# A change to a kernel

A Trainium2 kernel in Tile. Each change is traced through the code before it is run; then its result is given, and at the end why.

## The inputs

From the reference program:

~~~python
kernel_name = 'mk_gnn_resnorm_d1_gnn_r8_bc10ac'
def setup_inputs(seed: int=0):
    np.random.seed(seed)
    _w = jnp.asarray
    def _rec_inputs():
        import jax
        import jax.numpy as jnp
        _gk = jax.random.key(seed)
        x = -0.0008691 + 1 * jax.random.normal(jax.random.fold_in(_gk, 1), (6250, 128), jnp.float32)
        src = jax.random.randint(jax.random.fold_in(_gk, 2), (100000,), 0, 6250, jnp.int32)
        dst = jax.random.randint(jax.random.fold_in(_gk, 3), (100000,), 0, 6250, jnp.int32)
        _o = jnp.argsort(dst, stable=True)
        src = src[_o]
        dst = dst[_o]
        edge_type_2 = jax.random.randint(jax.random.fold_in(_gk, 12), (100000,), 0, 2, jnp.int32)
        return (x, src, dst, edge_type_2)
    x, src, dst, edge_type_2 = _rec_inputs()
    def _L0_gnn_setup():
        import jax, jax.numpy as jnp
        import numpy as np
        IN_DIM = 128
        OUT_DIM = 128
        N_NODES = 1250
        N_EDGES = 80000
        key = jax.random.key(seed)
        ks = jax.random.split(key, 9)
        X = jax.random.normal(ks[0], (N_NODES, IN_DIM), dtype=jnp.float32)
        edge_index = jax.random.randint(ks[1], (2, N_EDGES), 0, N_NODES, dtype=jnp.int64)
        edge_types = jax.random.randint(ks[2], (N_EDGES,), 0, 2, dtype=jnp.int64)
        s = 1.0 / np.sqrt(IN_DIM)
        W_data = jax.random.uniform(ks[3], (OUT_DIM, IN_DIM), minval=-s, maxval=s, dtype=jnp.float32)
        b_data = jax.random.uniform(ks[4], (OUT_DIM,), minval=-s, maxval=s, dtype=jnp.float32)
        W_control = jax.random.uniform(ks[5], (OUT_DIM, IN_DIM), minval=-s, maxval=s, dtype=jnp.float32)
        b_control = jax.random.uniform(ks[6], (OUT_DIM,), minval=-s, maxval=s, dtype=jnp.float32)
        W_self = jax.random.uniform(ks[7], (OUT_DIM, IN_DIM), minval=-s, maxval=s, dtype=jnp.float32)
        b_self = jax.random.uniform(ks[8], (OUT_DIM,), minval=-s, maxval=s, dtype=jnp.float32)
        return {'X': X, 'edge_index': edge_index, 'edge_types': edge_types, 'W_data': W_data, 'b_data': b_data, 'W_control': W_control, 'b_control': b_control, 'W_self': W_self, 'b_self': b_self}
    _L0_gnn_all = _L0_gnn_setup()
    _L0_gnn_in = {k: v for k, v in _L0_gnn_all.items() if k in ('W_data', 'b_data', 'W_control', 'b_control', 'W_self', 'b_self')}
    del _L0_gnn_all
    return {'x': x, 'src': src, 'dst': dst, 'edge_type_2': edge_type_2, 'L0_gnn_W_data': _L0_gnn_in['W_data'], 'L0_gnn_b_data': _L0_gnn_in['b_data'], 'L0_gnn_W_control': _L0_gnn_in['W_control'], 'L0_gnn_b_control': _L0_gnn_in['b_control'], 'L0_gnn_W_self': _L0_gnn_in['W_self'], 'L0_gnn_b_self': _L0_gnn_in['b_self']}
~~~

## The kernel

This version passes the check below. Parts that the changes do not touch are left out, as marked.

~~~python
from contextlib import ExitStack
from math import prod
import concourse.bass as bass
import concourse.tile as tile
from concourse import mybir
from concourse.bass import ds
from concourse.masks import make_identity
from concourse._compat import with_exitstack
F32 = mybir.dt.float32
BF16 = mybir.dt.bfloat16
I32 = mybir.dt.int32
AF = mybir.ActivationFunctionType
ALU = mybir.AluOpType
AX = mybir.AxisListType
SP = mybir.EngineType.SP
ACT = mybir.EngineType.Activation
PSUM = bass.MemoryType.PSUM
DRAM = bass.MemoryType.DRAM
P = 128
D = 128
D3 = 3 * D
N = 6250
E = 100000
NB = 49
NP = NB * P
EPS = 1e-05
BAD = 1e6
WN = 160
KT = 21
WIN = KT * P
GROUPS = [1, 2] + [4] * 8
NW = sum(GROUPS)
R = 32
W4 = WN - P
NT = 2 * NB
NS = 25
LIST = 64
EL = 6
BASE = 128.0
NGB = -(-(N - NW * WN) // P)
GT = [-(-(min(P, N - NW * WN - P * i) * 17) // P) + 1 for i in range(NGB)]
NBD = -(-(NW + NGB) // 16) * 16
RH = 4
RL = E // (125 * RH)
class Buf:
    def __init__(self, plan, pool, shape, dtype, name, bufs=1, room=None):
        self.pool, self.shape, self.dtype, self.name, self.bufs, self.room = (
            pool, shape, dtype, name, bufs, room)
        plan.rings.setdefault(name, []).append(self)
        self.users, self.keys, self.tile = [], {}, None
    @property
    def t(self):
        if self.tile is None:
            if self.room is None:
                self.tile = self.pool.tile(self.shape, self.dtype, name=self.name, bufs=self.bufs)
            else:
                p, *dims = self.shape
                t = self.pool.tile([p, self.room], self.dtype, name=self.name, bufs=self.bufs)
                names = "abcd"[: len(dims)]
                sizes = dict(zip(names, dims))
                self.tile = t[:, : prod(dims)].rearrange(
                    f"p ({' '.join(names)}) -> p {' '.join(names)}", **sizes)
        return self.tile
class Op:
    __slots__ = ("alts", "due", "lat", "deps", "after", "left", "ready", "start", "end", "out",
                 "index", "engine")
    def __init__(self, alts, due, lat):
        self.alts, self.due, self.lat = alts, due, lat
        self.deps, self.after, self.out = [], [], []
class Plan:
    SEM = 0.12
    OTHER = 0.5
    def __init__(self):
        self.ops, self.rings = [], {}
    def add(self, engine, dur, fn, due, r=(), w=(), lat=0.0):
        alts = engine if isinstance(engine, list) else [(engine, dur, fn)]
        op = Op(alts, due, lat)
        op.index = len(self.ops)
        self.ops.append(op)
        deps = set()
        for items, writes in ((r, False), (w, True)):
            for item in items:
                b, key = item if isinstance(item, tuple) else (item, None)
                for k, (ws, rs) in b.keys.items():
                    if key is None or k is None or k == key:
                        deps.update(ws)
                        if writes:
                            deps.update(rs)
                if writes and key is None:
                    b.keys = {}
                ws, rs = b.keys.setdefault(key, ([], []))
                if writes:
                    b.keys[key] = ([op], [])
                else:
                    rs.append(op)
                if not b.users or b.users[-1] is not op:
                    b.users.append(op)
        deps.discard(op)
        op.deps = list(deps)
        return op
    def since(self, op, engine):
        return op.ready + (0.0 if op.alts[0][0] == engine else self.OTHER)
    def run(self):
# ... lines 104 to 123 left out
        def offer(op):
            for e, _, _ in op.alts:
                lists.setdefault(e, []).append(op)
                free.setdefault(e, 0.0)
# ... lines 128 to 132 left out
        while len(order) < n:
# ... lines 134 to 144 left out
            if best is None:
                raise ValueError(self.stuck())
            t0, _, e, op = best
            dur, fn = next((d, f) for a, d, f in op.alts if a == e)
            op.start, op.end, op.engine = t0, t0 + dur, e
            free[e] = op.end
            for a, _, _ in op.alts:
                lists[a].remove(op)
            order.append((t0, len(order), op, fn))
            for o in op.out:
                if op in o.deps:
                    same = op.lat == 0 and all(a == e for a, _, _ in o.alts)
                    o.ready = max(o.ready, op.end + (0.0 if same else op.lat + self.SEM))
                    o.left -= 1
                if op in o.after:
                    o.ready = max(o.ready, op.start)
                    o.left -= 1
                if not o.left:
# ... lines 163 to 169 left out
        done = lambda o: o.left == -1 or hasattr(o, "start")
# ... lines 171 to 181 left out
def split(n, parts):
    return [n // parts + (i < n % parts) for i in range(parts)]
@with_exitstack
def kernel_body(ctx, tc, x, xt, edges, w, bias, out):
    nc = tc.nc
    const = ctx.enter_context(tc.tile_pool(name="const", bufs=1))
    total = const.tile([1, 1], I32, name="total")
    with ExitStack() as main:
        sums_over_windows(main, tc, x, xt, edges, w, bias, out, total)
    matched = nc.values_load(total[0:1, 0:1])
    with tc.If(matched != E), ExitStack() as rest:
        sums_over_all(rest, tc, x, xt, edges, w, bias, out)
def dve(cols, rate=1.04):
    return 0.07 + cols * rate / 1000
def act(cols):
    return 0.055 + cols / 1200
def sums_over_windows(ctx, tc, x, xt, edges, w, bias, out, total):
    nc = tc.nc
    V, A, G, T, S = nc.vector, nc.scalar, nc.gpsimd, nc.tensor, nc.sync
    dram = ctx.enter_context(tc.tile_pool(name="dram", bufs=1, space=DRAM))
    const = ctx.enter_context(tc.tile_pool(name="consts", bufs=1))
    work = ctx.enter_context(tc.tile_pool(name="work", bufs=2))
    ps = ctx.enter_context(tc.tile_pool(name="ps", bufs=1, space=PSUM))
    ctx.enter_context(tc.manual_schedule())
    plan = Plan()
    add = plan.add
    table = dram.tile([NT * P, D3], BF16, name="table")
    packed = dram.tile([len(GROUPS), 2, P, NT], BF16, name="packed")
    def B(pool, shape, dtype, name, bufs=1, room=None):
        return Buf(plan, pool, shape, dtype, name, bufs, room)
    def C(shape, dtype, name):
        return Buf(plan, const, shape, dtype, name, 1)
    T0 = 36.0
    TW = 13.0
    LAT = 0.15
    r0 = C([125, RH, 1], I32, "r0")
    add("SP", 0.1, lambda: S.dma_start(
        r0.t, edges.rearrange("(p h k) c -> p h (k c)", p=125, h=RH)[:, :, 1:2]), -10.0, w=[r0],
        lat=4.0)
    w_sb = C([D, D3], F32, "w_sb")
    b1 = C([1, D3], F32, "b1")
    add("ACT", 0.1, lambda: A.dma_start(w_sb.t, w), 0.0, [], [w_sb], lat=2.5)
    add("ACT", 0.1, lambda: A.dma_start(b1.t, bias), 0.0, [], [b1], lat=2.5)
    iota_f = C([P, P], F32, "iota_f")
    add("POOL", 0.4, lambda: G.iota(iota_f.t, pattern=[[1, P]], base=0, channel_multiplier=0,
                                    allow_small_or_imprecise_dtypes=True), 0.0, w=[iota_f])
    pid = C([P, 1], F32, "pid")
    add("POOL", 0.2, lambda: G.iota(pid.t, pattern=[[0, 1]], base=0, channel_multiplier=1,
                                    allow_small_or_imprecise_dtypes=True), 0.0, w=[pid])
    def vec(due, cols, fn, r, w, rate=1.04):
        return add("DVE", dve(cols, rate), fn, due, r, w)
    bound_f = C([P, NBD], F32, "bound_f")
# ... lines 234 to 253 left out
    iota1_b = C([P, WN], BF16, "iota1_b")
# ... lines 255 to 279 left out
    vec(1.5, P, lambda: V.tensor_scalar_mul(minus.t, ident.t, -1.0), [ident], [minus])
    wbase = C([P, NW], I32, "wbase")
    add("POOL", 0.2, lambda: G.iota(wbase.t, pattern=[[WN, NW]], base=-1, channel_multiplier=0),
        0.3, w=[wbase])
    one3 = C([P, P], BF16, "one3")
    vec(0.3, P, lambda: V.memset(one3.t, 0.0), [], [one3], 0.3)
    for i in range(3):
        vec(0.3, P, lambda i=i: V.memset(one3.t[R * i : R * i + 1, :], 1.0), [], [one3], 0.3)
    counts = C([P, len(GROUPS) + NGB], F32, "counts")
    low = lambda: B(ps, [P, 512], F32, "vt", 1)
    begun = C([125, RH, NBD], F32, "begun")
    r0f = C([125, RH], F32, "r0f")
    vec(0.3, 1, lambda: V.tensor_copy(r0f.t, r0.t[:, :, 0]), [r0], [r0f])
    sh0 = [125, RH, NBD]
    vec(0.3, RH * NBD, lambda: V.tensor_tensor(
        begun.t, bound_f.t[:125, None, :].to_broadcast(sh0), r0f.t[:, :, None].to_broadcast(sh0),
        op=ALU.is_gt), [r0f, bound_f], [begun])
    row_ps = low()
    def count_rows():
        for h in range(RH):
            T.matmul(row_ps.t[:NBD, 0:1], begun.t[:, h, :], ones.t[:125], start=h == 0,
                     stop=h == RH - 1)
# ... lines 302 to 311 left out
        in_offset=bass.IndirectOffsetOnAxis(ap=row_i.t[:, 0:1], axis=0)),
# ... lines 313 to 329 left out
    for a, b, top in tops:
        vec(0.9, b - a, lambda a=a, b=b, top=top: V.tensor_scalar_min(
            first.t[:, a:b], first_ps.t[:1, a:b], float(top)), [first_ps], [(first, a)])
    def load_edges(b, n, out_, due, buf, key, engine):
        def fn():
            eng, typ = (S, SP) if engine == "SP" else (A, ACT)
            if b:
                at = nc.values_load(
                    first.t[0:1, b : b + 1], engines=(typ,), min_val=0, max_val=E - n,
                    skip_runtime_bounds_check_because="it counts edges and is held to E - n")
                src = edges[ds(at, n), :]
            else:
                src = edges[:n, :]
            eng.dma_start(out_(), src.rearrange("(p k) c -> p k c", k=n // P))
        add(engine, 1.0 if b else 0.1, fn, due, [first] if b else [], [(buf, key)], lat=2.0)
    left = C([1, D3], F32, "left")
    mid = C([1, D3], BF16, "mid")
    brows = C([P, D3], BF16, "brows")
    vec(0.2, D3, lambda: V.memset(brows.t, 0.0), [], [brows], 0.3)
    add("ACT", 0.4, lambda: A.copy(brows.t[:1], b1.t), 0.5, [b1], [brows])
    vec(0.5, D3, lambda: V.tensor_sub(left.t, b1.t, brows.t[:1]), [b1, brows], [left])
    add("ACT", 0.4, lambda: A.copy(mid.t, left.t), 0.5, [left], [mid])
    vec(0.5, D3, lambda: V.tensor_sub(brows.t[2 * R : 2 * R + 1], left.t, mid.t), [left, mid],
        [(brows, 2)])
    add("ACT", 0.4, lambda: A.copy(brows.t[R : R + 1], mid.t), 0.6, [mid], [(brows, 1)])
    evict = lambda o, src, cols, due, r, w, lat=0.0: add(
        [("ACT", act(cols), lambda: A.copy(o(), src())),
         ("DVE", dve(cols), lambda: V.tensor_copy(o(), src()))], None, None, due, r, w, lat)
    copy = lambda o, src, cols, due, r, w: add(
        [("ACT", 0.1 + cols / 1000, lambda: A.copy(o(), src())),
         ("DVE", 0.11 + cols * 0.00104, lambda: V.tensor_copy(o(), src()))], None, None, due, r, w)
    m3 = C([P, NT, D3], BF16, "m3")
    tv = table.rearrange("(b p) c -> p b c", p=P)
    table_b = Buf(plan, None, None, None, "table_b")
    packed_b = Buf(plan, None, None, None, "packed_b")
    CH = 4
    XC = 4 * WN
    MS = 1.3
    DQ = 10
    chunks = {}
    m3_key = lambda g: [(m3, (min(g, NS - 1), i)) for i in range(3)]
    for q in range(NS):
        bs = range(2 * q, min(2 * q + 2, NB))
        nb = len(bs)
        c = 2 * q // CH
        due = 4.0 + MS * q
        if c not in chunks:
            n = min(CH, NB - c * CH) * P
            chunks[c] = xa = B(work, [D, n], F32, "xc", 3, XC)
            e = ("ACT", A) if c % 2 else ("SP", S)
            add(e[0], 0.1, lambda xa=xa, c=c, n=n, e=e: e[1].dma_start(
                xa.t, xt[:, c * CH * P : c * CH * P + n]), due - 4, [], [xa], lat=3.0)
        xa = chunks[c]
        mp = B(ps, [P, 512], F32, "g", 3)
        for i, b in enumerate(bs):
            def product(i=i, b=b, c=c, xa=xa, mp=mp, q=q):
                o = mp.t[:, 256 * i : 256 * i + 256]
                at = (b - c * CH) * P
                T.matmul(o, xa.t[:, at : at + P], w_sb.t[:, : 2 * D], start=i == 0, stop=False,
                         skip_group_check=True)
                T.matmul(o, one3.t, brows.t[:, : 2 * D], start=False, stop=q < DQ,
                         skip_group_check=True)
            add("PE", 0.58, product, due, [xa, w_sb, one3, brows], [mp])
        ts = slice(4 * q, 4 * q + 2 * nb)
        n = 2 * nb * D
        pv3 = lambda mp=mp, nb=nb: mp.t[:, : 2 * nb * D].rearrange("p (t f) -> p t f", f=D)
        mv3 = lambda i, ts=ts: m3.t[:, ts, i * D : (i + 1) * D]
        if q < DQ:
# ... lines 398 to 400 left out
            add("DVE", dve(n), lambda pv3=pv3, mv3=mv3, r1=r1: V.tensor_sub(r1.t, pv3(), mv3(0)),
                due + 1.2, [mp, (m3, (q, 0))], [r1])
            add("ACT", act(n), lambda mv3=mv3, r1=r1: A.copy(mv3(1), r1.t), due + 1.8, [r1],
                [(m3, (q, 1))])
            add("DVE", dve(n), lambda mv3=mv3, r1=r1: V.tensor_sub(mv3(2), r1.t, mv3(1)),
                due + 2.4, [r1, (m3, (q, 1))], [(m3, (q, 2))])
        for i in range(3 if q >= DQ else 0):
            d = due + 0.6 + 1.2 * i
            evict(lambda mv3=mv3, i=i: mv3(i), pv3, n, d, [mp], [(m3, (q, i))])
            if i < 2:
                def less_(mp=mp, ts=ts, i=i, nb=nb):
                    for h in range(nb):
                        T.matmul(mp.t[:, 256 * h : 256 * h + 256], minus.t,
                                 m3.t[:, ts.start + 2 * h : ts.start + 2 * h + 2,
                                      i * D : (i + 1) * D],
                                 start=False, stop=i == 1, skip_group_check=True)
                add("PE", 0.11 * nb, less_, d + 0.6, [minus, (m3, (q, i))], [mp])
        e = ("ACT", A) if q % 2 else ("SP", S)
        add(e[0], 0.1, lambda ts=ts, e=e: e[1].dma_start(tv[:, ts, :], m3.t[:, ts, :]), due + 8,
            m3_key(q), [(table_b, q)], lat=3.5)
    def own(o, lhs, n):
        qs = [(j, min(R, n - R * j)) for j in range(-(-n // R))]
        for j, m in qs:
            T.matmul(o(j, m), lhs(j, m), w_sb.t[:, 2 * D :], start=False, stop=False,
                     skip_group_check=True)
        for j, m in qs:
            T.matmul(o(j, m), one3.t[:, :m], brows.t[:, 2 * D :], start=False, stop=False,
                     skip_group_check=True)
    def close(tag, n0, step, rows, sums_a, block, due):
        nw = len(sums_a)
        nb = nw + bool(block)
        m0 = rows
        xr = B(work, [P, nb, D], F32, "xr" + tag, 2, (5 if tag == "" else 1) * D)
        h = xr
        pick = lambda ap: ap[n0 : n0 + nw * step, :].rearrange("(b p) f -> p b f", p=step)[:m0]
        late = m3_key(6)
        add("SP", 0.1, lambda: S.dma_start(xr.t[:m0, :nw, :], pick(x)), due - 20, late,
            [(xr, ("x", k)) for k in range(nw)], lat=2.5)
        mb = R * len(block)
        if block:
            xb = B(work, [D, len(block), W4], F32, "xb", 2, 4 * W4)
            for j, (at, _) in enumerate(block):
                add("SP", 0.1, lambda at=at, j=j: S.dma_start(
                    xr.t[R * j : R * j + R, nw, :], x[at : at + R, :]), due - 20, late,
                    [(xr, ("x", nw + j))], lat=2.5)
                add("SP", 0.1, lambda at=at, j=j: S.dma_start(
                    xb.t[:, j, :], xt[:, at : at + R]), due - 20, late, [(xb, j)], lat=2.5)
            f = low()
            def mms():
                o = lambda j, m: f.t[R * j : R * j + R, :D]
                for j, (_, bs) in enumerate(block):
                    T.matmul(o(j, R), fold.t, bs.t, start=True, stop=False, skip_group_check=True)
                own(o, lambda j, m: xb.t[:, j, :], mb)
            add("PE", 0.6, mms, due, [xb, w_sb, one3, brows, fold] + [b for _, b in block], [f])
        mv = B(work, [P, nb, 2], F32, "mv" + tag, 2, 10)
        for k in range(nb):
            if k < nw:
                a, da = sums_a[k]
                m = m0
                s = B(work, [P, D], F32, "s", 3)
                add("ACT", act(D), lambda a=a, s=s, m=m: A.copy(s.t[:m], a.t[:m, 0:D]), da, [a],
                    [s])
                for c in (1, 2):
                    vec(da, D, lambda a=a, s=s, c=c, m=m: V.tensor_add(
                        s.t[:m], s.t[:m], a.t[:m, c * D : (c + 1) * D]), [a, s], [s])
                keys = [("x", k)]
                got, src = s, lambda s=s, m=m: s.t[:m]
            else:
                da, m = due + 1, mb
                keys = [("x", nw + j) for j in range(len(block))]
                got, src = f, lambda f=f, m=m: f.t[:m, :D]
            vec(da, D, lambda src=src, k=k, m=m: V.scalar_tensor_tensor(
                h.t[:m, k, :], src(), 0.0, xr.t[:m, k, :], op0=ALU.max, op1=ALU.add),
                [got] + [(xr, key) for key in keys], [(h, ("a", k))] + [(h, key) for key in keys])
            st = B(work, [P, 6], F32, "st", 4)
            add("DVE", 0.2, lambda k=k, st=st, m=m: V.bn_stats(st.t[:m], h.t[:m, k, :]), da + 1,
                [(h, ("a", k))], [st])
            add("DVE", 0.1, lambda k=k, st=st, m=m: V.bn_aggr(mv.t[:m, k, :], st.t[:m]), da + 1,
                [st], [(mv, k)])
        v, s0, rr, q, rstd, nm = (B(work, [P, nb], F32, k + tag, 2, 5)
                                  for k in ("v", "s0", "rr", "q", "rstd", "nm"))
        due2 = due + 2
        parts = [(slice(0, nb), m0)] if not block or mb == m0 else [
            (slice(0, nw), m0), (slice(nw, nb), mb)]
        for c, m in parts:
            small = lambda fn, r, w, e="DVE", d=.07: add(e, d, fn, due2, r, w)
            key = c.start
            small(lambda c=c, m=m: V.tensor_scalar_add(v.t[:m, c], mv.t[:m, c, 1], EPS), [mv],
# ... lines 489 to 515 left out
        for j, (at, _) in enumerate(block):
# ... lines 517 to 519 left out
    def ranks(gi, w0, nw, when, step, engines):
# ... lines 521 to 529 left out
        fl = lambda b: b.t.rearrange("p k w d -> p (k w) d")
        f2 = lambda b: b.t.rearrange("p k w -> p (k w)")[:, :, None].to_broadcast([P, n, 2])
        F = lambda name, dt=F32: B(work, [P, KT, nw], dt, name, 1, rm)
        F2 = lambda name: B(work, [P, KT, nw, 2], BF16, name, 1, 2 * rm)
        rel, lows, inside, far, u, pay = (F(k) for k in ("rel", "low", "inside", "far", "u", "pay"))
        cb, lo = F("cb", I32), F("lo", I32)
# ... lines 536 to 570 left out
        for ci in range(4):
            hot, k0, k1 = hots[ci], ks[ci], ks[ci + 1]
            for k in range(k0, k1):
                due = when + 2 + step * k
                vec(due - (2.0 if k else 0.5), nw * NT, lambda k=k, hot=hot, k0=k0: V.tensor_tensor(
# ... lines 576 to 579 left out
                    [st1, iota1_b], [(hot, k)], 0.52)
                def mm(wt, k, start, stop, hot=hot, k0=k0):
                    m = hot.t[:, k - k0].rearrange("p w c -> p (w c)")
                    for j in range(4):
                        T.matmul(acc.t[R * j : R * j + R, : nw * NT], wt.t[:, R * j : R * j + R],
                                 m, start=start, stop=stop, skip_group_check=True)
# ... lines 586 to 607 left out
            for i, f in enumerate((lo1, to1)):
# ... lines 609 to 611 left out
                vec(dc, m * R, lambda tf=tf: tf(V), [hr, f], [(two, i)], 0.52)
            def scatter(k0=k0, k1=k1, two=two, hot=hot):
                for k in range(k0, k1):
                    for i in range(nw):
                        q = 64 * (i % 2)
                        T.matmul(vv()[q : q + 64, i // 2, :],
                                 two.t[:, (k - k0) * nw + i].rearrange("p f r -> p (f r)"),
                                 hot.t[:, k - k0, i, :], start=k == 0 and i < 2, stop=k == KT - 1,
                                 skip_group_check=True)
# ... lines 621 to 625 left out
        def take():
            if both:
                A.copy(vs.t[:, :both], vv()[:, :both])
            if both < nh:
                A.copy(vs.t[:64, both], vv()[:64, both])
        add("ACT", act(nh * NT), take, d2 + 1, [vt], [vs])
        def put():
            if both:
                S.dma_start(packed[gi, :both].rearrange("h p c -> p h c"), vs.t[:, :both])
            if both < nh:
                S.dma_start(packed[gi, both, :64], vs.t[:64, both])
        add("SP", 0.1, put, d2 + 1, [vs], [(packed_b, gi)], lat=2.0)
        to_d = B(work, [P, nw, NS, 2], BF16, "to_d", 2, 4 * NS * 2)
        for t in range(4):
            nx = NS if t < 2 else NS - 1
            for par in range(min(2, nw)):
                pn = (nw + 1 - par) // 2
                copy(lambda t=t, par=par, nx=nx: to_d.t[R * t : R * t + R, par : nw : 2, :nx, :],
                     lambda t=t, par=par, nx=nx, pn=pn:
                     vs.t[par * 64 + R : par * 64 + 2 * R, :pn, t : NT : 4][:, :, :, None]
                     .to_broadcast([R, pn, nx, 2]), pn * nx * 2, d2 + 2, [vs],
                     [(to_d, ("m", t, par))])
        pv = B(work, [P, nw, KT], F32, "pv", 1, rm)
        d3 = d2 + 3
        vec(d3, n, lambda: V.scalar_tensor_tensor(
            pv.t, slot.t.rearrange("p k w -> p w k"), BASE + R - 0.5,
            pay.t.rearrange("p k w -> p w k"), op0=ALU.is_ge, op1=ALU.mult), [slot, pay], [pv])
        m8 = B(work, [P, nw, 8], F32, "m8", 1, 32)
        for i in range(nw):
            vec(d3, KT, lambda i=i: V.max(m8.t[:, i, :], pv.t[:, i, :]), [pv], [(m8, i)])
        fl8 = B(work, [P, nw, 8], F32, "fl8", 1, 32)
        n8 = B(work, [P, nw], F32, "n8", 1, 4)
# ... lines 658 to 663 left out
        def prefix():
            for j in range(4):
                T.matmul(sp_ps.t[R * j : R * j + R, 0:nw], ltri.t[:, R * j : R * j + R], n8b.t,
                         start=True, stop=True, skip_group_check=True)
# ... lines 668 to 671 left out
        s4 = [P, nw, EL, 2]
# ... lines 673 to 691 left out
        def listed():
            for i in range(nw):
                q = 64 * (i % 2)
                o = 8 + 4 * (i // 2)
                for e in range(EL):
                    T.matmul(sp_ps.t[q : q + 64, o : o + 3], hl.t[:, i * EL + e, :],
                             f4.t[:, i, e, :], start=e == 0, stop=e == EL - 1,
                             skip_group_check=True)
        add("PE", 0.03 * nw * EL, listed, d3, [hl, f4], [sp_ps])
        ls = B(work, [P, nh, 3], F32, "ls", 1, 6)
        at = B(work, [P, nh], I32, "at", 1, 2)
# ... lines 703 to 709 left out
        for par in range(min(2, nw)):
# ... lines 711 to 748 left out
        return to_d, gls
    def sums(gi, w0, nw, placed):
        to_d, gls = placed
        xc = B(work, [D, nw * WN], F32, "xc", 3, XC)
# ... lines 753 to 755 left out
        for i in range(nw):
# ... lines 757 to 766 left out
                add("DVE", dve(half * NT, 0.26), lambda sp=sp, rs=rs: V.tensor_scalar(
                    sp.t[:, rs], sp.t[:, rs], pid1.t, None, op0=ALU.is_equal), due - 4 + q,
                    [sp, pid1], [sp])
# ... lines 770 to 779 left out
            for g in range(NS):
# ... lines 781 to 783 left out
                def stage1(g=g, gp=gp, sp=sp, last=last):
                    for t in range(2 if last else 4):
                        T.matmul(gp.t[R * t : R * t + R, :D3], sp.t[:, :, 4 * g + t],
                                 m3.t[:, 4 * g + t, :], start=True, stop=True)
# ... lines 788 to 796 left out
                def stage2(g=g, gs=gs, a=a, hot2=hot2, last=last):
                    for j in range(4):
                        T.matmul(a.t[R * j : R * j + R, :D3], hot2.t[:, g, R * j : R * j + R],
                                 gs.t, start=g == 0, stop=False, skip_group_check=True)
                    for c in range(3):
                        T.matmul(a.t[R * c : R * c + R, D3:], hot2.t[:, g, P:],
                                 gs.t[:, c * D : (c + 1) * D], start=False, stop=last,
                                 skip_group_check=True)
                add("PE", 0.22, stage2, d + 0.9, [gs, (hot2, g // 5)], [a])
                if g == 12:
                    def own_a(i=i, a=a, xc=xc):
                        own(lambda j, m: a.t[R * j : R * j + R, :D],
                            lambda j, m: xc.t[:, i * WN + R * j : i * WN + R * j + R], P)
                    add("PE", 0.3, own_a, d + 1, [xc, w_sb, one3, brows], [a])
            bs = B(work, [3 * R, D], F32, "bs", 5)
            evict(lambda bs=bs: bs.t, lambda a=a: a.t[: 3 * R, D3:], D, due + TW + 0.8, [a], [bs])
            got.append((w0 + i, a, due + TW + 0.8, bs))
        return got
    def gathered(bi, when, step):
        nt, n0 = GT[bi], NW * WN + bi * P
        nn = min(P, N - n0)
        gi = len(GROUPS) + bi
        top = max(GT)
        G2 = lambda name, dt=F32: B(work, [P, nt], dt, "t_" + name, 2, top)
        raw = B(work, [P, nt, 3], I32, "t_raw", 2, 3 * top)
        load_edges(NW + bi, nt * P, lambda: raw.t, when - 12, raw, None, "SP")
        rel, lows, ins, far, code = (G2(k) for k in ("rel", "lows", "ins", "far", "code"))
        cb, idx = G2("cb", I32), G2("idx", I32)
        d = when - 6
        vec(d, nt, lambda: V.tensor_scalar_add(rel.t, raw.t[:, :, 1], 1.0 - n0), [raw], [rel])
        vec(d, nt, lambda: V.tensor_single_scalar(lows.t, rel.t, nn + 0.5, op=ALU.is_lt), [rel],
            [lows])
        vec(d, nt, lambda: V.scalar_tensor_tensor(
            ins.t, rel.t, 0.5, lows.t, op0=ALU.is_ge, op1=ALU.mult,
            accum_out=counts.t[:, gi : gi + 1]), [rel, lows], [ins, (counts, gi)])
        vec(d, nt, lambda: V.tensor_single_scalar(cb.t, raw.t[:, :, 0], 7,
                                                  op=ALU.arith_shift_right), [raw], [cb])
        vec(d, nt, lambda: V.tensor_single_scalar(far.t, raw.t[:, :, 2], 0.0, op=ALU.not_equal),
            [raw], [far])
        vec(d, nt, lambda: V.tensor_add(far.t, far.t, cb.t), [far, cb], [far])
        vec(d, nt, lambda: V.scalar_tensor_tensor(
            idx.t, far.t, 128.0, raw.t[:, :, 0], op0=ALU.mult, op1=ALU.add), [far, raw], [idx])
        vec(d, nt, lambda: V.tensor_mul(code.t, rel.t, ins.t), [rel, ins], [code])
        xc = B(work, [D, P], F32, "t_xc", 2)
        add("SP", 0.1, lambda: S.dma_start(xc.t[:, :nn], xt[:, n0 : n0 + nn]), when, m3_key(6), [xc],
            lat=2.5)
        ga = B(ps, [P, 512], F32, "ga", 1)
        for k in range(nt):
            at = when + step * k
            m = B(work, [P, D3], BF16, "t_msg", 8)
            add("POOL", 1.25, lambda m=m, k=k: G.indirect_dma_start(
                out=m.t, out_offset=None, in_=table[:, :],
                in_offset=bass.IndirectOffsetOnAxis(ap=idx.t[:, k : k + 1], axis=0)),
                at, [idx, table_b], [m], lat=2.0)
            hot = B(work, [P, P], BF16, "t_hot", 4)
            vec(at + 2, P, lambda hot=hot, k=k: V.tensor_scalar(
                hot.t, iota1_b.t[:, :P], code.t[:, k : k + 1], None, op0=ALU.is_equal),
                [code, (iota1_b, 0)], [hot], 0.26)
            def mm(m=m, hot=hot, k=k):
                for j in range(-(-nn // R)):
                    T.matmul(ga.t[R * j : R * j + R, :D3], hot.t[:, R * j : R * j + R], m.t,
                             start=k == 0, stop=False, skip_group_check=True)
            add("PE", 0.165, mm, at + 4.5, [hot, m], [ga])
        end = when + step * nt + 6
        add("PE", 0.3, lambda: own(lambda j, m: ga.t[R * j : R * j + m, :D],
                                   lambda j, m: xc.t[:, R * j : R * j + m], nn), end,
            [xc, w_sb, one3, brows], [ga])
        close("g", n0, nn, nn, [(ga, end)], [], end + 2)
    w0 = 0
    todo = []
    for gi, nw in enumerate(GROUPS):
        if gi == 0:
            when, step, engines = 3.0, 0.9, ["SP"]
        elif gi == 1:
            when, step, engines = 18.0, 1.1, ["SP", "ACT"]
        else:
            when, step, engines = T0 + w0 * TW - 58, 1.8, ["SP"]
            if gi == 2:
                when, step = 36.0, 1.3
        todo.append((gi, w0, nw, when, step, engines))
        w0 += nw
    placed = [ranks(*a) for a in todo]
    held = []
    for gi, w0, nw, *_ in todo:
        got = sums(gi, w0, nw, placed[gi])
        held += [(i * WN + P, bs) for i, _, _, bs in got]
        block, held = (held, []) if gi else ([], held)
        close("", w0 * WN, WN, P, [(a, d) for _, a, d, _ in got], block,
              T0 + (w0 + nw) * TW + 2)
    total_tiles = sum(GT)
    g0, g1 = T0 + 2 * TW, T0 + (NW - 2) * TW
    done = 0
    for bi, nt in enumerate(GT):
        gathered(bi, g0 + (g1 - g0) * done / total_tiles, (g1 - g0) / max(total_tiles, 20))
        done += nt
    total_ps = low()
    nt = len(GROUPS) + NGB
    add("PE", 0.1, lambda: T.matmul(total_ps.t[:1, :nt], ones.t, counts.t, start=True, stop=True),
        1e4, [ones, counts], [total_ps])
    total_f = C([1, 1], F32, "total_f")
    vec(1e4, nt, lambda: V.tensor_reduce(total_f.t, total_ps.t[:1, :nt], axis=AX.X, op=ALU.add),
        [total_ps], [total_f])
    vec(1e4, 1, lambda: V.tensor_copy(total, total_f.t), [total_f], [])
    plan.run()
def sums_over_all(ctx, tc, x, xt, edges, w, bias, out):
    nc = tc.nc
    dram = ctx.enter_context(tc.tile_pool(name="dram_all", bufs=1, space=DRAM))
    const = ctx.enter_context(tc.tile_pool(name="const_all", bufs=1))
    work = ctx.enter_context(tc.tile_pool(name="work_all", bufs=2))
    ps = ctx.enter_context(tc.tile_pool(name="ps_all", bufs=1, space=PSUM))
    EC = 125
    rows = dram.tile([2 * NP, D], F32, name="rows_all")
    own = dram.tile([NP, D], F32, name="own_all")
    sums = dram.tile([N + P, D], F32, name="sums")
    w_sb = const.tile([D, D3], F32, name="w_all")
    nc.sync.dma_start(w_sb, w)
    b_sb = const.tile([1, D3], F32, name="b_all")
    nc.sync.dma_start(b_sb, bias)
    one = const.tile([1, P], F32, name="one_all")
    nc.vector.memset(one, 1.0)
    for b in range(NB):
        xs = work.tile([D, P], F32, name="xs_all")
        nc.sync.dma_start(xs, xt[:, b * P : (b + 1) * P])
        y = ps.tile([P, D3], F32, name="y_all")
        nc.tensor.matmul(y, xs, w_sb, start=True, stop=False)
        nc.tensor.matmul(y, one, b_sb, start=False, stop=True)
        ys = work.tile([P, D3], F32, name="ys_all")
# ... lines 924 to 928 left out
    ident = const.tile([P, P], F32, name="ident_all")
    make_identity(nc, ident)
    earlier = const.tile([P, P], F32, name="earlier")
    nc.vector.memset(earlier, 1.0)
    nc.gpsimd.affine_select(earlier, earlier, pattern=[[-1, P]], compare_op=ALU.is_gt,
                            fill=0.0, base=0, channel_multiplier=1)
    spare = const.tile([P, 1], F32, name="spare")
    nc.gpsimd.iota(spare, pattern=[[0, 1]], base=N, channel_multiplier=1,
                   allow_small_or_imprecise_dtypes=True)
    zero = const.tile([P, D], F32, name="zero")
    nc.vector.memset(zero, 0.0)
    for n0 in range(0, N + P, P):
        n = min(P, N + P - n0)
        nc.sync.dma_start(sums[n0 : n0 + n, :], zero[:n])
    with tc.For_i(0, E, EC) as i:
        e = work.tile([EC, 3], I32, name="e")
        nc.sync.dma_start(e, edges[ds(i, EC), :])
        far = work.tile([EC, 1], I32, name="far_all")
        nc.vector.tensor_scalar(far, e[:, 2:3], 0.0, float(NP), op0=ALU.not_equal, op1=ALU.mult)
        idx1 = work.tile([EC, 1], I32, name="idx1")
        nc.vector.tensor_add(idx1, far, e[:, 0:1])
        m = work.tile([EC, D], F32, name="m")
# ... lines 951 to 954 left out
        to = work.tile([EC, 1], F32, name="to")
        nc.vector.tensor_copy(to, e[:, 1:2])
        to_ps = ps.tile([EC, EC], F32, name="to_ps")
        nc.tensor.transpose(to_ps, to.to_broadcast([EC, EC]), ident[:EC, :EC])
        same = work.tile([EC, EC], F32, name="same")
        nc.vector.tensor_single_scalar(same, to_ps, to, op=ALU.is_equal)
        again = work.tile([EC, EC], F32, name="again")
        n_again = work.tile([EC, 1], F32, name="n_again")
        nc.vector.scalar_tensor_tensor(again, same, 1.0, earlier[:EC, :EC], op0=ALU.mult,
                                       op1=ALU.mult, accum_out=n_again)
        away = work.tile([EC, 1], F32, name="away")
        nc.vector.tensor_sub(away, spare[:EC], to)
        nc.vector.scalar_tensor_tensor(away, n_again, 0.0, away, op0=ALU.is_gt, op1=ALU.mult)
        dest = work.tile([EC, 1], I32, name="dest")
        nc.vector.tensor_add(dest, away, to)
        sum_ps = ps.tile([EC, D], F32, name="sum_ps")
        nc.tensor.matmul(sum_ps, same, m, start=True, stop=True)
        sm = work.tile([EC, D], F32, name="sm")
# ... lines 973 to 977 left out
    for b in range(NB):
# ... lines 979 to 981 left out
        for name, src in (("s_in", sums), ("o_in", own), ("x_in", x)):
            t = work.tile([P, D], F32, name=name)
            nc.sync.dma_start(t[:n], src[bs, :])
            parts.append(t)
        h = work.tile([P, D], F32, name="h_all")
        nc.vector.tensor_add(h[:n], parts[0][:n], parts[1][:n])
        nc.vector.scalar_tensor_tensor(h[:n], h[:n], 0.0, parts[2][:n], op0=ALU.max, op1=ALU.add)
        st = work.tile([P, 6], F32, name="st_all")
        nc.vector.bn_stats(st[:n], h[:n])
        mv = work.tile([P, 2], F32, name="mv_all")
        nc.vector.bn_aggr(mv[:n], st[:n])
        v = work.tile([P, 4], F32, name="v_all")
# ... lines 994 to 1003 left out
def kernel(x, src, dst, edge_type_2, L0_gnn_W_data, L0_gnn_b_data, L0_gnn_W_control,
# ... lines 1005 to 1021 left out
    args = [
        nc.dram_tensor(name, a.shape, mybir.dt.from_np(a.dtype), kind="ExternalInput").ap()
        for name, a in arrays.items()
    ]
    args.append(nc.dram_tensor("out_0", (N, D), F32, kind="ExternalOutput").ap())
# ... lines 1027 to 1031 left out
~~~

## The check

Each version is built for the chip and then run in the instruction-level simulator with its race detector on. The run must end, and the outputs must be finite and agree with the reference within bounds. A version can fail by a data race, a semaphore race, a deadlock, NaN or inf, wrong values, a read of memory that it has not written, or a refusal by the build. The simulator fills memory that was never written with NaN and refuses most reads of bytes that still belong to an earlier tile. Tile gives a tile its slot at its first write; tiles of one tag take their slots in the order in which the code first writes them, while other ready work may be reordered; a deadlock over slots is found when the kernel is built. The race detector takes semaphore waits and drains, with what follows from them, as order. Queue order serves between TensorE's matmuls and transposes, except in the row-tile case below; on another engine it does not order a compute instruction's write after an earlier compute instruction's read, whatever the distance. It also counts as data races, when nothing orders them, two engines on one PSUM bank and 32-partition quadrant, reads included; two matmuls from different row tiles of one tiling mode into one bank and quadrant; and two Pool instructions in which different Q7 cores both read or both write the same 16 partitions, the cores being counted from each operand's start partition. A wait on an engine's compute instruction covers its earlier compute instructions. Most reads of SBUF or PSUM bytes last written under another tensor's name are refused, padding included.

## Change 1, to the kernel above

~~~diff
--- before.py
+++ after.py
@@ -28,7 +28,7 @@
 WN = 160
 KT = 21
 WIN = KT * P
-GROUPS = [1, 2] + [4] * 8
+GROUPS = [1, 2] + [4] * 6 + [2]
 NW = sum(GROUPS)
 R = 32
 W4 = WN - P
@@ -39,6 +39,7 @@
 BASE = 128.0
 NGB = -(-(N - NW * WN) // P)
 GT = [-(-(min(P, N - NW * WN - P * i) * 17) // P) + 1 for i in range(NGB)]
+GB = 4
 NBD = -(-(NW + NGB) // 16) * 16
 RH = 4
 RL = E // (125 * RH)
@@ -68,7 +69,7 @@
         self.alts, self.due, self.lat = alts, due, lat
         self.deps, self.after, self.out = [], [], []
 class Plan:
-    SEM = 0.12
+    HOP = {"PE": 0.22, "ACT": 0.15, "DVE": 0.11, "POOL": 0.12, "SP": 0.12}
     OTHER = 0.5
     def __init__(self):
         self.ops, self.rings = [], {}
@@ -154,7 +155,7 @@
             for o in op.out:
                 if op in o.deps:
                     same = op.lat == 0 and all(a == e for a, _, _ in o.alts)
-                    o.ready = max(o.ready, op.end + (0.0 if same else op.lat + self.SEM))
+                    o.ready = max(o.ready, op.end + (0.0 if same else op.lat + self.HOP[e]))
                     o.left -= 1
                 if op in o.after:
                     o.ready = max(o.ready, op.start)
@@ -213,7 +214,7 @@
         return Buf(plan, const, shape, dtype, name, 1)
     T0 = 36.0
     TW = 13.0
-    LAT = 0.15
+    LAT = 0.1
     r0 = C([125, RH, 1], I32, "r0")
     add("SP", 0.1, lambda: S.dma_start(
         r0.t, edges.rearrange("(p h k) c -> p h (k c)", p=125, h=RH)[:, :, 1:2]), -10.0, w=[r0],
@@ -286,6 +287,7 @@
     for i in range(3):
         vec(0.3, P, lambda i=i: V.memset(one3.t[R * i : R * i + 1, :], 1.0), [], [one3], 0.3)
     counts = C([P, len(GROUPS) + NGB], F32, "counts")
+    vec(2, 1, lambda: V.memset(counts.t, 0.0), [], [counts])
     low = lambda: B(ps, [P, 512], F32, "vt", 1)
     begun = C([125, RH, NBD], F32, "begun")
     r0f = C([125, RH], F32, "r0f")
@@ -358,6 +360,8 @@
     copy = lambda o, src, cols, due, r, w: add(
         [("ACT", 0.1 + cols / 1000, lambda: A.copy(o(), src())),
          ("DVE", 0.11 + cols * 0.00104, lambda: V.tensor_copy(o(), src()))], None, None, due, r, w)
+    acopy = lambda o, src, cols, due, r, w: add(
+        "ACT", 0.1 + cols / 1000, lambda: A.copy(o(), src()), due, r, w)
     m3 = C([P, NT, D3], BF16, "m3")
     tv = table.rearrange("(b p) c -> p b c", p=P)
     table_b = Buf(plan, None, None, None, "table_b")
@@ -376,11 +380,11 @@
         if c not in chunks:
             n = min(CH, NB - c * CH) * P
             chunks[c] = xa = B(work, [D, n], F32, "xc", 3, XC)
-            e = ("ACT", A) if c % 2 else ("SP", S)
+            e = ("ACT", A) if c == 1 else ("SP", S)
             add(e[0], 0.1, lambda xa=xa, c=c, n=n, e=e: e[1].dma_start(
-                xa.t, xt[:, c * CH * P : c * CH * P + n]), due - 4, [], [xa], lat=3.0)
+                xa.t, xt[:, c * CH * P : c * CH * P + n]), due - 5, [], [xa], lat=3.0)
         xa = chunks[c]
-        mp = B(ps, [P, 512], F32, "g", 3)
+        mp = B(ps, [P, 512], F32, *(("a", 2) if q % 5 > 2 else ("g", 3)))
         for i, b in enumerate(bs):
             def product(i=i, b=b, c=c, xa=xa, mp=mp, q=q):
                 o = mp.t[:, 256 * i : 256 * i + 256]
@@ -415,9 +419,11 @@
                                       i * D : (i + 1) * D],
                                  start=False, stop=i == 1, skip_group_check=True)
                 add("PE", 0.11 * nb, less_, d + 0.6, [minus, (m3, (q, i))], [mp])
-        e = ("ACT", A) if q % 2 else ("SP", S)
-        add(e[0], 0.1, lambda ts=ts, e=e: e[1].dma_start(tv[:, ts, :], m3.t[:, ts, :]), due + 8,
-            m3_key(q), [(table_b, q)], lat=3.5)
+        if q % 2 or q == NS - 1:
+            t0 = 4 * (q - q % 2)
+            add("SP", 0.1, lambda t0=t0, t1=ts.stop: S.dma_start(
+                tv[:, t0:t1, :], m3.t[:, t0:t1, :]), due + 8, m3_key(q) + m3_key(q - q % 2),
+                [(table_b, q)], lat=4.5)
     def own(o, lhs, n):
         qs = [(j, min(R, n - R * j)) for j in range(-(-n // R))]
         for j, m in qs:
@@ -439,12 +445,14 @@
         mb = R * len(block)
         if block:
             xb = B(work, [D, len(block), W4], F32, "xb", 2, 4 * W4)
+            b0, b1_ = block[0][0] - P, block[-1][0] + R
             for j, (at, _) in enumerate(block):
                 add("SP", 0.1, lambda at=at, j=j: S.dma_start(
                     xr.t[R * j : R * j + R, nw, :], x[at : at + R, :]), due - 20, late,
                     [(xr, ("x", nw + j))], lat=2.5)
-                add("SP", 0.1, lambda at=at, j=j: S.dma_start(
-                    xb.t[:, j, :], xt[:, at : at + R]), due - 20, late, [(xb, j)], lat=2.5)
+            add("SP", 0.1, lambda: S.dma_start(
+                xb.t, xt[:, b0:b1_].rearrange("d (b p) -> d b p", p=WN)[:, :, P:]), due - 20, late,
+                [xb], lat=2.5)
             f = low()
             def mms():
                 o = lambda j, m: f.t[R * j : R * j + R, :D]
@@ -458,22 +466,20 @@
                 a, da = sums_a[k]
                 m = m0
                 s = B(work, [P, D], F32, "s", 3)
-                add("ACT", act(D), lambda a=a, s=s, m=m: A.copy(s.t[:m], a.t[:m, 0:D]), da, [a],
-                    [s])
-                for c in (1, 2):
-                    vec(da, D, lambda a=a, s=s, c=c, m=m: V.tensor_add(
-                        s.t[:m], s.t[:m], a.t[:m, c * D : (c + 1) * D]), [a, s], [s])
+                vec(da, D3 + 70, lambda a=a, s=s, m=m: V.tensor_reduce(
+                    s.t[:m], a.t[:m, :D3].rearrange("p (c d) -> p d c", c=3), axis=AX.X,
+                    op=ALU.add), [a], [s])
                 keys = [("x", k)]
                 got, src = s, lambda s=s, m=m: s.t[:m]
             else:
                 da, m = due + 1, mb
                 keys = [("x", nw + j) for j in range(len(block))]
                 got, src = f, lambda f=f, m=m: f.t[:m, :D]
-            vec(da, D, lambda src=src, k=k, m=m: V.scalar_tensor_tensor(
+            vec(da, D + 70, lambda src=src, k=k, m=m: V.scalar_tensor_tensor(
                 h.t[:m, k, :], src(), 0.0, xr.t[:m, k, :], op0=ALU.max, op1=ALU.add),
                 [got] + [(xr, key) for key in keys], [(h, ("a", k))] + [(h, key) for key in keys])
             st = B(work, [P, 6], F32, "st", 4)
-            add("DVE", 0.2, lambda k=k, st=st, m=m: V.bn_stats(st.t[:m], h.t[:m, k, :]), da + 1,
+            add("DVE", 0.28, lambda k=k, st=st, m=m: V.bn_stats(st.t[:m], h.t[:m, k, :]), da + 1,
                 [(h, ("a", k))], [st])
             add("DVE", 0.1, lambda k=k, st=st, m=m: V.bn_aggr(mv.t[:m, k, :], st.t[:m]), da + 1,
                 [st], [(mv, k)])
@@ -640,7 +646,7 @@
             nx = NS if t < 2 else NS - 1
             for par in range(min(2, nw)):
                 pn = (nw + 1 - par) // 2
-                copy(lambda t=t, par=par, nx=nx: to_d.t[R * t : R * t + R, par : nw : 2, :nx, :],
+                acopy(lambda t=t, par=par, nx=nx: to_d.t[R * t : R * t + R, par : nw : 2, :nx, :],
                      lambda t=t, par=par, nx=nx, pn=pn:
                      vs.t[par * 64 + R : par * 64 + 2 * R, :pn, t : NT : 4][:, :, :, None]
                      .to_broadcast([R, pn, nx, 2]), pn * nx * 2, d2 + 2, [vs],
@@ -812,56 +818,78 @@
             evict(lambda bs=bs: bs.t, lambda a=a: a.t[: 3 * R, D3:], D, due + TW + 0.8, [a], [bs])
             got.append((w0 + i, a, due + TW + 0.8, bs))
         return got
-    def gathered(bi, when, step):
-        nt, n0 = GT[bi], NW * WN + bi * P
-        nn = min(P, N - n0)
-        gi = len(GROUPS) + bi
-        top = max(GT)
-        G2 = lambda name, dt=F32: B(work, [P, nt], dt, "t_" + name, 2, top)
-        raw = B(work, [P, nt, 3], I32, "t_raw", 2, 3 * top)
-        load_edges(NW + bi, nt * P, lambda: raw.t, when - 12, raw, None, "SP")
-        rel, lows, ins, far, code = (G2(k) for k in ("rel", "lows", "ins", "far", "code"))
-        cb, idx = G2("cb", I32), G2("idx", I32)
-        d = when - 6
-        vec(d, nt, lambda: V.tensor_scalar_add(rel.t, raw.t[:, :, 1], 1.0 - n0), [raw], [rel])
-        vec(d, nt, lambda: V.tensor_single_scalar(lows.t, rel.t, nn + 0.5, op=ALU.is_lt), [rel],
+    gbase = C([P, NGB], I32, "gbase")
+    add("POOL", 0.2, lambda: G.iota(gbase.t, pattern=[[P, NGB]], base=NW * WN - 1,
+                                    channel_multiplier=0), 3, w=[gbase])
+    def gathered(bis, when, step):
+        nt, k_ = GT[bis[0]], len(bis)
+        n = nt * k_
+        gi = len(GROUPS) + bis[0]
+        top = GB * max(GT)
+        raw = B(work, [P, k_, nt, 3], I32, "t_raw", 2, 3 * top)
+        for j, bi in enumerate(bis):
+            load_edges(NW + bi, nt * P, lambda j=j: raw.t[:, j], when - 14 + 0.1 * j, raw, j, "SP")
+        G2 = lambda name, dt=F32: B(work, [P, k_, nt], dt, "t_" + name, 1, top)
+        rel, lows, ins, far = (G2(k) for k in ("rel", "lows", "ins", "far"))
+        cb, idx = G2("cb", I32), B(work, [P, n], I32, "t_idx", 2, top)
+        code = B(work, [P, n, 2], BF16, "t_code", 2, 2 * top)
+        d = when - 8
+        nn = min(P, N - NW * WN - P * bis[0])
+        fl = lambda b: b.t.rearrange("p b k -> p (b k)")
+        f2 = lambda b: fl(b)[:, :, None].to_broadcast([P, n, 2])
+        vec(d, n, lambda: V.tensor_sub(
+            rel.t, raw.t[:, :, :, 1], gbase.t[:, bis[0] : bis[0] + k_, None].to_broadcast(
+                [P, k_, nt])), [raw, gbase], [rel])
+        vec(d, n, lambda: V.tensor_single_scalar(lows.t, rel.t, nn + 0.5, op=ALU.is_lt), [rel],
             [lows])
-        vec(d, nt, lambda: V.scalar_tensor_tensor(
+        vec(d, n, lambda: V.scalar_tensor_tensor(
             ins.t, rel.t, 0.5, lows.t, op0=ALU.is_ge, op1=ALU.mult,
             accum_out=counts.t[:, gi : gi + 1]), [rel, lows], [ins, (counts, gi)])
-        vec(d, nt, lambda: V.tensor_single_scalar(cb.t, raw.t[:, :, 0], 7,
-                                                  op=ALU.arith_shift_right), [raw], [cb])
-        vec(d, nt, lambda: V.tensor_single_scalar(far.t, raw.t[:, :, 2], 0.0, op=ALU.not_equal),
-            [raw], [far])
-        vec(d, nt, lambda: V.tensor_add(far.t, far.t, cb.t), [far, cb], [far])
-        vec(d, nt, lambda: V.scalar_tensor_tensor(
-            idx.t, far.t, 128.0, raw.t[:, :, 0], op0=ALU.mult, op1=ALU.add), [far, raw], [idx])
-        vec(d, nt, lambda: V.tensor_mul(code.t, rel.t, ins.t), [rel, ins], [code])
-        xc = B(work, [D, P], F32, "t_xc", 2)
-        add("SP", 0.1, lambda: S.dma_start(xc.t[:, :nn], xt[:, n0 : n0 + nn]), when, m3_key(6), [xc],
-            lat=2.5)
-        ga = B(ps, [P, 512], F32, "ga", 1)
-        for k in range(nt):
-            at = when + step * k
-            m = B(work, [P, D3], BF16, "t_msg", 8)
-            add("POOL", 1.25, lambda m=m, k=k: G.indirect_dma_start(
-                out=m.t, out_offset=None, in_=table[:, :],
-                in_offset=bass.IndirectOffsetOnAxis(ap=idx.t[:, k : k + 1], axis=0)),
-                at, [idx, table_b], [m], lat=2.0)
-            hot = B(work, [P, P], BF16, "t_hot", 4)
-            vec(at + 2, P, lambda hot=hot, k=k: V.tensor_scalar(
-                hot.t, iota1_b.t[:, :P], code.t[:, k : k + 1], None, op0=ALU.is_equal),
-                [code, (iota1_b, 0)], [hot], 0.26)
-            def mm(m=m, hot=hot, k=k):
-                for j in range(-(-nn // R)):
-                    T.matmul(ga.t[R * j : R * j + R, :D3], hot.t[:, R * j : R * j + R], m.t,
-                             start=k == 0, stop=False, skip_group_check=True)
-            add("PE", 0.165, mm, at + 4.5, [hot, m], [ga])
-        end = when + step * nt + 6
-        add("PE", 0.3, lambda: own(lambda j, m: ga.t[R * j : R * j + m, :D],
-                                   lambda j, m: xc.t[:, R * j : R * j + m], nn), end,
-            [xc, w_sb, one3, brows], [ga])
-        close("g", n0, nn, nn, [(ga, end)], [], end + 2)
+        vec(d, n, lambda: V.tensor_single_scalar(cb.t, raw.t[:, :, :, 0], 7,
+                                                 op=ALU.arith_shift_right), [raw], [cb])
+        vec(d, n, lambda: V.tensor_single_scalar(far.t, raw.t[:, :, :, 2], 0.0,
+                                                 op=ALU.not_equal), [raw], [far])
+        vec(d, n, lambda: V.tensor_add(far.t, far.t, cb.t), [far, cb], [far])
+        vec(d, n, lambda: V.scalar_tensor_tensor(
+            idx.t.rearrange("p (b k) -> p b k", k=nt), far.t, 128.0, raw.t[:, :, :, 0],
+            op0=ALU.mult, op1=ALU.add), [far, raw], [idx])
+        vec(d, 2 * n, lambda: V.tensor_tensor(code.t, f2(rel), f2(ins), op=ALU.mult), [rel, ins],
+            [code])
+        KB = 6
+        for j, bi in enumerate(bis):
+            n0 = NW * WN + bi * P
+            xc = B(work, [D, P], F32, "t_xc", 2)
+            start = when + step * nt * j
+            add("SP", 0.1, lambda xc=xc, n0=n0: S.dma_start(xc.t[:, :nn], xt[:, n0 : n0 + nn]),
+                start, m3_key(6), [xc], lat=2.5)
+            ga = B(ps, [P, 512], F32, "ga", 1)
+            for k in range(nt):
+                at = start + step * k
+                kk = j * nt + k
+                if k % KB == 0:
+                    kn = min(KB, nt - k)
+                    hot = B(work, [P, kn, P], BF16, "t_hot", 2, KB * P)
+                    s4 = [P, kn, P // 2, 2]
+                    vec(at + 1, kn * P, lambda hot=hot, kk=kk, kn=kn, s4=s4: V.tensor_tensor(
+                        hot.t.rearrange("p k (c d) -> p k c d", d=2),
+                        iota1_b.t[:, :P].rearrange("p (c d) -> p c d", d=2)[:, None]
+                        .to_broadcast(s4), code.t[:, kk : kk + kn, None, :].to_broadcast(s4),
+                        op=ALU.is_equal), [code, (iota1_b, 0)], [hot], 0.52)
+                m = B(work, [P, D3], BF16, "t_msg", 6)
+                add("POOL", 1.25, lambda m=m, kk=kk: G.indirect_dma_start(
+                    out=m.t, out_offset=None, in_=table[:, :],
+                    in_offset=bass.IndirectOffsetOnAxis(ap=idx.t[:, kk : kk + 1], axis=0)),
+                    at, [idx, table_b], [m], lat=2.0)
+                def mm(m=m, hot=hot, k=k, ga=ga):
+                    for i in range(-(-nn // R)):
+                        T.matmul(ga.t[R * i : R * i + R, :D3], hot.t[:, k % KB, R * i : R * i + R],
+                                 m.t, start=k == 0, stop=False, skip_group_check=True)
+                add("PE", 0.165, mm, at + 4.5, [hot, m], [ga])
+            end = start + step * nt + 6
+            add("PE", 0.3, lambda ga=ga, xc=xc: own(
+                lambda i, m: ga.t[R * i : R * i + m, :D],
+                lambda i, m: xc.t[:, R * i : R * i + m], nn), end, [xc, w_sb, one3, brows], [ga])
+            close("g", n0, nn, nn, [(ga, end)], [], end + 2)
     w0 = 0
     todo = []
     for gi, nw in enumerate(GROUPS):
@@ -883,12 +911,15 @@
         block, held = (held, []) if gi else ([], held)
         close("", w0 * WN, WN, P, [(a, d) for _, a, d, _ in got], block,
               T0 + (w0 + nw) * TW + 2)
-    total_tiles = sum(GT)
     g0, g1 = T0 + 2 * TW, T0 + (NW - 2) * TW
+    step = max((g1 - g0) / max(sum(GT), 20), 1.3)
     done = 0
-    for bi, nt in enumerate(GT):
-        gathered(bi, g0 + (g1 - g0) * done / total_tiles, (g1 - g0) / max(total_tiles, 20))
-        done += nt
+    full = len(GT) - (GT[-1] != GT[0])
+    for b0 in range(0, NGB, GB):
+        for bis in (range(b0, min(b0 + GB, full)), range(max(b0, full), min(b0 + GB, NGB))):
+            if len(bis):
+                gathered(list(bis), g0 + step * done, step)
+                done += sum(GT[bi] for bi in bis)
     total_ps = low()
     nt = len(GROUPS) + NGB
     add("PE", 0.1, lambda: T.matmul(total_ps.t[:1, :nt], ones.t, counts.t, start=True, stop=True),
~~~

### Trace

1. Hunks in order.
- `GROUPS`: NW, NGB, GT and the shapes of `counts`, `wbase`, `packed`.
- `GB = 4`, used by the gather blocks.
- `SEM` becomes `HOP`, read at `self.HOP[e]`. `LAT` is a cost number.
- `counts` gets a DVE memset.
- `acopy` fixes the `to_d` copies to ACT.
- Chunk loads: engine and due change.
- `mp` takes PSUM tag "a" (2) when q % 5 > 2, else "g" (3).
- Table stores are paired, all on SP.
- `xb` is one DMA instead of one per block.
- `close`: one `tensor_reduce` replaces an ACT copy and two adds.
- `gathered` takes up to four blocks; new `gbase`, batched `t_hot`.
- The driver loop over blocks changes.

2. Sizes. NW = 1 + 2 + 24 + 2 = 29, and 29·160 = 4640 nodes. The remaining 1610 give NGB = 13, the last block holding 74. GT is twelve 18s and an 11 (1258/128 rounds up to 10, plus 1). NBD: 42 rounds up to 48, unchanged, so `row_ps.t[:NBD]` keeps its shape. `counts` has 9 + 13 = 22 columns. `wbase` has 29.

3. Driver loop. `full` = 13 − 1 = 12. b0 = 0 gives [0..3] and range(12, 4), which is empty; 4 and 8 give [4..7] and [8..11]; 12 gives range(12, 12), empty, then [12]. Every block comes once, and no batch mixes tile counts. sum(GT) = 227, g0 = 62, g1 = 387, step = 325/227 ≈ 1.43.

4. Does any `counts` column stay unwritten? Gather batches write columns 9, 13, 17 and 21; ranks use 0 to 8. Columns 10–12, 14–16 and 18–20 have no accumulator. `V.memset(counts.t, 0.0)` with `w=[counts]` covers them. It is added before `placed`, and a later `(counts, gi)` write meets key None in `b.keys`, so it depends on the memset. The total matmul reads zeros there.

5. Gather operands. First batch: k_ = 4, nt = 18, n = 72, top = 72. `raw` needs 4·18·3 = 216 = 3·top. Each `load_edges` fills `raw.t[:, j]`, [128,18,3], from 2304 rows with k = 18. Keys 0 to 3 are written, and readers name `raw` whole, so they depend on all four. The last batch has [128,1,11,3] and loads 1408 rows.
`gbase` column i is 4639 + 128i, so `rel` = dst − n0 + 1, as before. `nn` comes from `bis[0]`: 128 for full batches, 74 for the last. `code` = rel·ins lies in 0..128, exact in BF16, and misses are 0, which matches nothing in iota1_b if that begins at 1, as its name and old use suggest.

6. Does the batched one-hot index past its tile? kk = 18j + k. For k = 0, 6, 12 kn is 6; in the last batch it is 6, then 5. `code.t[:, kk:kk+kn, None, :]` ends at 72 or 11. Output [P,kn,64,2] against iota [P,1,64,2] broadcast gives value 2c+d+1 at column 2c+d, which is right. Matmul reads `hot.t[:, k % KB, ...]`; at k = 10, index 4 of 5. `hot`, `m`, `ga` are bound as defaults, so late emission reads the right buffers. All operands are in SBUF with three free dimensions, the form `s4 = [P, nw, EL, 2]` also has.

7. Rings. `t_rel` and the like have one slot, `t_idx` and `t_code` two. Batch 3 needs batch 1's `idx` after its 72 gathers; those wait only for `idx`, `table_b` and `t_msg` slots. `t_msg` slots free by matmuls needing `hot` and `ga`; `ga` frees by the reduce in `close`. No path leads from batch 1 to batch 3. Whether the planner orders rings by code or by due is in left-out lines of `run`.

8. `mp` on tag "a". q = 3, 4, 8, 9, ..., 23, 24 use it. The windows' `a` is created in partly left-out lines of `sums`; columns `D3:` of 512 fit the same bank shape. Does a matmul inherit stale has_written bits? Each `mp` begins with `start=i == 0`; the Trainium skill's PSUM page says that clears the whole bank's bits over the written quadrants, so the second half overwrites. Reads stop at 2·nb·D: 256 columns at q = 24, all written. Chunk products run before the sums that need m3, so sharing the ring closes no cycle visible here.

9. Paired stores. q = 1: t0 = 0, stop 8. q = 13: t0 = 48, stop 56. q = 24: t0 = 96, stop 98 = NT. Together they cover 0..98. Dependencies name all three parts of both q's, so no half is stored early; q = 24 lists its keys twice, and deps is a set. The gather reads `table_b` with key None, hence waits for every store.

10. `xb`. gi = 1: at = 128, 288, 448, so b0 = 0, b1_ = 480 = 3·160, and `[:, :, P:]` is [128,3,32]. gi = 2: 480 to 1120. gi = 8: two blocks, 320 columns. The slice begins at each block's `at`. The writer takes `xb` whole and `mms` reads it whole. In gi = 8 nb = 3 of room 5 and mb = 64, which takes the `parts` branch that gi = 1 takes with 96.

11. `tensor_reduce`. The view "p (c d) -> p d c" sums three FP32 columns into s[:m]. Stage2 writes all 128 partitions for `a`; for the last `ga`, matmuls write 96 rows and m = 74. There is one PSUM input. `evict` may read the same bank from ACT at once. That would be a bank conflict, but Tile serialises two engines on one bank within a tensor, and the old ACT copy is gone.

12. `acopy` keeps the views; nw = 2 gives pn = 1 for both parities. `HOP` has all five engine names, and `e` is still the chosen engine there, as `offer` has its own. Whether a left-out planner line still names `SEM` is not visible.

13. Space per partition. Old gather tags: 1344 + 448 + 1024 + 6144 + 1024 = 9984 bytes. New: 1440 + 1728 + 576 + 576 + 1024 + 4608 + 3072 = 13024. Growth is about 3 KiB; the total cannot be formed from printed lines.

14. Should a block overflow its loaded rows, the count differs from E and `sums_over_all` recomputes, so that alone gives no wrong value.

15. No fault found. Riskiest new access: the matmul read of `counts` columns that no accumulator writes, closed by `V.memset(counts.t, 0.0)`. What remains is space and left-out planner lines. The forecast is a pass.

Verdict before the run: it passes the check (chance of passing: 77 in 100).

### Result

The version passed the check. It also gave the right result on a Trainium2 chip.

## Why change 1 passed

A near version read memory that it had not written, or went out of bounds:

~~~text
RuntimeError: Attempt to read data for sbuf tensor counts_131 (id: 34) accessed memory that's partially uninitialized
~~~

From that version to this one:

~~~diff
--- before.py
+++ after.py
@@ -29,5 +29,5 @@
 KT = 21
 WIN = KT * P
-GROUPS = [1, 2] + [4] * 6
+GROUPS = [1, 2] + [4] * 6 + [2]
 NW = sum(GROUPS)
 R = 32
@@ -288,4 +288,5 @@
         vec(0.3, P, lambda i=i: V.memset(one3.t[R * i : R * i + 1, :], 1.0), [], [one3], 0.3)
     counts = C([P, len(GROUPS) + NGB], F32, "counts")
+    vec(2, 1, lambda: V.memset(counts.t, 0.0), [], [counts])
     low = lambda: B(ps, [P, 512], F32, "vt", 1)
     begun = C([125, RH, NBD], F32, "begun")
~~~

The easiest break is the final `T.matmul(total_ps.t[:1, :nt], ones.t, counts.t, ...)`, which reads all 22 columns of `counts` on 128 partitions. The old `gathered` took one block per call and wrote one column per block through `accum_out=counts.t[:, gi : gi + 1]`. The new one takes up to four blocks, with `gi = len(GROUPS) + bis[0]`, so the gather writes only columns 9, 13, 17 and 21. Columns 10–12, 14–16 and 18–20 have no accumulator.

`V.memset(counts.t, 0.0)` gives them their bytes. It carries `w=[counts]` and is added before `placed`, so each `(counts, gi)` accumulation depends on it and the matmul depends on both. The empty columns add zero to `matched`.

The near version lacks that memset. Its `GROUPS` is also shorter by the final `[2]`, which gives 8 groups and 16 gather blocks: the gather then writes columns 8, 12, 16, 20 and 23 of 24, so columns without an accumulator remain there too, and the change of `GROUPS` alone would not remove the fault. Its message, "sbuf tensor counts_131 ... partially uninitialized", names the same tensor. The reading instruction is not named; likely it is this matmul, the only printed reader.

The deciding rule comes from the message: most reads that take in unwritten bytes of an SBUF tensor are refused, as this one was. In the kernel before the change, the per-block accumulator writes protected the same read.

The trace in hindsight. Step 4 decided it: it listed the columns that no accumulator writes, found the memset and followed the key None dependency. The near version's message confirms that very risk. Step 4's "ranks use 0 to 8" rests on left-out lines of `ranks`; the memset covers those columns in any case. Steps 7, 12 and 13 left open the ring order in `run`, any remaining `SEM`, and the space total; the pass settles that this build meets none of them. Step 8 rested partly on left-out lines of `sums`, and step 11 on Tile's bank tracking; for both, the race detector reported nothing in this run.

To carry over. When a change batches calls that each wrote one column of a shared accumulator, list the columns still written and check that something initialises the others before an instruction reads the whole tensor.
